# A change to a kernel

A Trainium2 kernel in raw Bass for eight cores. Each change is traced through the code before it is run; then its result is given, and at the end why.

## The inputs

The reference program's inputs, by name, type and shape, before any split over the cores:

~~~text
L0_attn_hidden_states: float32 [8, 2048, 1024]
L0_attn_ln1_g: float32 [1024]
L0_attn_ln1_b: float32 [1024]
L0_attn_ln2_g: float32 [1024]
L0_attn_ln2_b: float32 [1024]
L0_attn_q_U: float32 [1024, 16, 48]
L0_attn_q_V: float32 [16, 48, 64]
L0_attn_q_b: float32 [16, 64]
L0_attn_k_U: float32 [1024, 16, 48]
L0_attn_k_V: float32 [16, 48, 64]
L0_attn_k_b: float32 [16, 64]
L0_attn_v_U: float32 [1024, 16, 48]
L0_attn_v_V: float32 [16, 48, 64]
L0_attn_v_b: float32 [16, 64]
L0_attn_out_U: float32 [1024, 768]
L0_attn_out_V: float32 [768, 1024]
L0_attn_out_b: float32 [1024]
L0_attn_fc1_U: float32 [1024, 512]
L0_attn_fc1_V: float32 [512, 4096]
L0_attn_fc1_b: float32 [4096]
L0_attn_fc2_U: float32 [4096, 512]
L0_attn_fc2_V: float32 [512, 1024]
L0_attn_fc2_b: float32 [1024]
L0_ffn_W_r: float32 [1024, 1024]
L0_ffn_W_k: float32 [1024, 1024]
L0_ffn_W_v: float32 [1024, 1024]
L0_ffn_mu_r: float32 [1024]
L0_ffn_mu_k: float32 [1024]
~~~

## The kernel

This version passes the check below. Parts that the changes do not touch are left out, as marked.

~~~python
import numpy as np
from contextlib import ExitStack
import concourse.bass as bass
import concourse.mybir as mybir
from concourse.bass_utils import run_bass_kernel_spmd
F32 = mybir.dt.float32
BF16 = mybir.dt.bfloat16
AF = mybir.ActivationFunctionType
ALU = mybir.AluOpType
D = 1024
T = 2048
CH = 8
NH = 16
DH = 64
RQ = 48
HQ = 24
NM = 6
VC = 8 * (RQ + 1)
NP = 8
NB = 4
# ... lines 21 to 27 stand in the diff
    a = np.asarray(a)
    assert a.dtype == np.float32, a.dtype
    return a
def feat_chunks(A):
    A = np.ascontiguousarray(_f32(A))
    C, X = A.shape
    return np.ascontiguousarray(A.reshape(C // 128, 128, X).transpose(1, 0, 2).reshape(128, -1))
# ... lines 35 to 40 stand in the diff
        s, p = h % 2, h // 2
        P[64 * s:64 * s + 64, 128 * p + 64 * s:128 * p + 64 * s + width] = blocks[h]
    return P
def prep_host(inputs):
    g = {}
    g["wrT"] = feat_chunks(np.ascontiguousarray(_f32(inputs["L0_ffn_W_r"]).T))
    wk = _f32(inputs["L0_ffn_W_k"]).T.reshape(CH, 128, 4, 256)
    g["wkT"] = np.ascontiguousarray(wk.transpose(1, 2, 0, 3).reshape(128, -1))
    g["wvT"] = feat_chunks(np.ascontiguousarray(_f32(inputs["L0_ffn_W_v"]).T))
    kU = _f32(inputs["L0_attn_k_U"])
    kUT = np.zeros((128, NP, D), np.float32)
    for h in range(NH):
        s, p = h % 2, h // 2
        kUT[64 * s:64 * s + RQ, p, :] = kU[:, h, :].T
    g["kUT"] = kUT.reshape(128, -1)
    qU = _f32(inputs["L0_attn_q_U"])
    g["qU"] = np.ascontiguousarray(
        qU.reshape(CH, 128, NM, 128).transpose(1, 2, 0, 3).reshape(128, -1))
    vU = _f32(inputs["L0_attn_v_U"])
    vUp = np.zeros((128, 2, CH, 8, RQ + 1), np.float32)
    vUp[:, :, :, :, 0:RQ] = vU.reshape(CH, 128, 2, 8, RQ).transpose(1, 2, 0, 3, 4)
    g["vU"] = vUp.reshape(128, -1)
    qV, kV, vV = (_f32(inputs["L0_attn_%s_V" % n]) for n in "qkv")
    qb, kb = _f32(inputs["L0_attn_q_b"]), _f32(inputs["L0_attn_k_b"])
# ... lines 65 to 70 stand in the diff
    g["vVT"] = pair_diag([vVq[h] for h in range(NH)], DH)
    g["outU"] = feat_chunks(inputs["L0_attn_out_U"])
    g["outV"] = feat_chunks(inputs["L0_attn_out_V"])
    g["fc1U"] = feat_chunks(inputs["L0_attn_fc1_U"])
    f1V = _f32(inputs["L0_attn_fc1_V"])
    g["fc1V"] = np.ascontiguousarray(
        f1V.reshape(4, 128, 4, 1024).transpose(1, 2, 0, 3).reshape(128, -1))
# ... lines 78 to 90 left out
    add("b2", vec_cols(inputs["L0_attn_ln2_b"]))
    add("zero", np.zeros((128, 1), np.float32))
    add("one", np.ones((128, 1), np.float32))
    add("eps", np.full((128, 1), EPS, np.float32))
    add("ident", np.eye(128, dtype=np.float32))
    g["smalls"] = np.ascontiguousarray(np.concatenate(cols, axis=1))
# ... lines 97 to 101 left out
    q = np.arange(128)
    addb("tri", (q[None, :] >= q[:, None]).astype(np.float32))
    addb("kb", vec_cols(kb.reshape(-1)))
    qbd = np.zeros((128, NH), np.float32)
    for h in range(NH):
        qbd[64 * (h % 2):64 * (h % 2) + DH, h] = qb[h]
    addb("qbd", qbd)
    pad = np.zeros((128, 32 - HQ), np.float32)
    addb("vpad", pad)
    addb("vb", vec_cols(_f32(inputs["L0_attn_v_b"]).reshape(-1)))
    g["bconsts"] = np.ascontiguousarray(np.concatenate(bcols, axis=1))
    g["bconsts_reg"] = breg
    g["outb_row"] = _f32(inputs["L0_attn_out_b"]).reshape(1, D)
    g["fc2b_row"] = _f32(inputs["L0_attn_fc2_b"]).reshape(1, D)
    return g
class FfnSems:
    def __init__(self, sem, n):
# ... lines 119 to 125 left out
        self.xr = sem(n + "_xr")
# ... lines 127 to 136 left out
def build_program(host):
    nc = bass.Bass("TRN2", target_bir_lowering=False)
    es = ExitStack()
    def sem(name):
        return es.enter_context(nc.semaphore(name))
    x_in = nc.dram_tensor("x_in", [T, D], F32, kind="ExternalInput").ap()
    x_out = nc.dram_tensor("x_out", [T, D], F32, kind="ExternalOutput").ap()
# ... lines 144 to 150 stand in the diff
    room = nc.sbuf_usable_end
    K = 1024
    def place(name, cols, dtype, off):
        n = cols * (4 if dtype == F32 else 2)
        assert off + n <= room, (name, off, n, room)
        return nc.alloc_sbuf_tensor_at(name, [128, cols], dtype, offset=off)
    o = base
    def const(name, cols, dtype):
        nonlocal o
        t = place(name, cols, dtype, o)
        o = (o + cols * (4 if dtype == F32 else 2) + 31) // 32 * 32
        return t
    csts = const("csts", host["smalls"].shape[1], F32)
    bcst = const("bcst", host["bconsts"].shape[1], BF16)
    bo_bc = const("bo_bc", D, F32)
    fb_bc = const("fb_bc", D, F32)
    ident = const("ident", 128, BF16)
    st6 = const("st6", 48, F32)
    mvA, rsA, nmA = const("mvA", 32, F32), const("rsA", 16, F32), const("nmA", 16, F32)
    mvB, vvB, sdB = const("mvB", 32, F32), const("vvB", 32, F32), const("sdB", 32, F32)
    rzB, nnB = const("rzB", 32, F32), const("nnB", 32, F32)
    sdA, sdC, sdD = const("sdA", 16, F32), const("sdC", 16, F32), const("sdD", 16, F32)
# ... lines 173 to 179 stand in the diff
    rq = [const("rq%d" % i, TB // 32, F32) for i in range(2)]
    R = o
    def at(name, cols, dtype, kb):
        return place(name, cols, dtype, R + int(kb * K))
    X = at("X", NT * D, F32, 0)
    f0, f3 = Ffn(), Ffn()
    wk0, wr0, wv0 = at("wk0", CH * D, BF16, 72), at("wr0", CH * D, BF16, 88), at("wv0", CH * D, BF16, 104)
    f0.zT = [at("zTa%d" % i, CH * TB, BF16, 120 + 8 * i) for i in range(2)]
    f0.XR = [at("XRa%d" % i, CH * TB, BF16, 136 + 8 * i) for i in range(2)]
    f0.XK = at("XKa", CH * TB, BF16, 152)
    f0.KA = at("KAa", CH * TB, BF16, 160)
    f0.krl = [at("krla%d" % i, 1024, BF16, 168 + 2 * i) for i in range(2)]
    f0.rt = [at("rta%d" % i, 1024, BF16, 172 + 2 * i) for i in range(2)]
    f0.tt = [at("tta%d" % i, 1024, F32, (176, 180, 192)[i]) for i in range(3)]
    zt = [at("zt%d" % i, D, BF16, 184 + 2 * i) for i in range(4)]
    x1T = [at("x1T%d" % b, CH * TB, BF16, (64, 0, 8, 16)[b]) for b in range(NB)]
    QK = [at("QK%d" % i, 2 * T, BF16, (24, 32, 128, 176)[i]) for i in range(4)]
    QS = [at("QS%d" % j, 2 * TB, BF16, 144 + 2 * j) for j in range(NB)]
    CN = [at("CN%d" % b, 6 * TB, BF16, (40, 48, 56, 160)[b]) for b in range(NB)]
    cs = [at("cs%d" % b, TB, BF16, (46, 54, 62, 166)[b]) for b in range(NB)]
    vU = at("vU", 2 * CH * VC, BF16, 72)
    qU = [at("qU%d" % i, 1024, BF16, (84.5, 184, 186)[i]) for i in range(3)]
# ... lines 202 to 208 stand in the diff
    ctt = [at("ctt%d" % i, TB, F32, 168 + 2 * i) for i in range(2)]
    cb = [at("cb%d" % i, TB, BF16, 172 + i) for i in range(2)]
    Wo = at("Wo", 6 * D, BF16, 0)
    oU = at("oU", CH * 768, BF16, 88)
    AoT = at("AoT", 6 * 768, BF16, 72)
    oB = at("oB", 6 * 128, BF16, 174)
    oVp = [at("oV%d" % i, D, BF16, (100, 102, 64, 66, 68, 70)[i]) for i in range(6)]
    S = [at("S%d" % t, D, F32, kb) for t, kb in enumerate(
# ... lines 217 to 236 left out
    f0.x = lambda t: X[:, D * t:D * (t + 1)]
    f3.x = lambda t: S[t][:, :]
    f0.wk = lambda c, dk: wk0[:, 2048 * (dk // 2) + 256 * c + 128 * (dk % 2):][:, 0:128]
    f0.wr = lambda c: wr0[:, D * c:D * (c + 1)]
    f0.wv = lambda c: wv0[:, D * c:D * (c + 1)]
# ... lines 242 to 244 left out
    with ExitStack() as ps:
        DB = [ps.enter_context(nc.psum_tensor("db%d" % i, [128, 2 * TB], F32)) for i in range(4)]
    with ExitStack() as ps:
        PT = [ps.enter_context(nc.psum_tensor("pt%d" % i, [128, 4 * TB], BF16)) for i in range(4)]
    with ExitStack() as ps:
        SD = ps.enter_context(nc.psum_tensor("sd", [128, 5 * TB], F32))
        CT = ps.enter_context(nc.psum_tensor("ct", [128, TB], F32))
        UB = [ps.enter_context(nc.psum_tensor("ub%d" % i, [128, TB], F32)) for i in range(2)]
# ... lines 253 to 257 left out
    def bsl(name, j0, n):
        off = breg[name] + j0
        return bcst[:, off:off + n]
# ... lines 261 to 264 left out
    d_const, d_bconst = sem("d_const"), sem("d_bconst")
    d_x = [sem("d_x%d" % t) for t in range(7)]
    d_wk = [sem("d_wkp%d" % p) for p in range(4)]
    d_wr, d_wv = sem("d_wr"), sem("d_wv")
    d_sp = [sem("d_sp%d" % b) for b in range(NB)]
    d_tr = [sem("d_tr%d" % i) for i in range(4)]
    d_hV = sem("d_hV")
    d_vU = [sem("d_vU%d" % i) for i in range(2)]
# ... lines 273 to 279 stand in the diff
    reloaded = [48 if t < 7 else 16 for t in range(NT)]
    d_acc = [sem("d_acc%d" % b) for b in range(NB)]
    d_f1U, d_f2V = sem("d_f1U"), sem("d_f2V")
    d_f1V = [sem("d_f1V%d" % q) for q in range(4)]
    d_f2U = [sem("d_f2U%d" % q) for q in range(4)]
    d_tu = [sem("d_tu%d" % i) for i in range(4)]
    d_out = sem("d_out")
    F0, F3 = FfnSems(sem, "f0"), FfnSems(sem, "f3")
    F0.z = sem("f0_z")
# ... lines 289 to 299 left out
    def pe_r(pe, F, f, b, t):
        if t == 0:
            pe.wait_ge(F.xr, b + 1)
# ... lines 303 to 339 left out
    def dve_kv(dve, F, f, b, t):
        n, k = 4 * b + t, len(f.tt)
        if n >= k:
            dve.wait_ge(F.add, n - k + 1)
        dve.wait_ge(F.sig, n + 1)
        dve.scalar_tensor_tensor(f.tt[n % k][:, :], DB[2 * t % 4 + 1][:, :], 0.5, f.rt[t % 2][:, :],
                                 ALU.mult, ALU.mult)._wait_ge(F.v, n + 1).then_inc(F.kv, 1)
# ... lines 347 to 370 left out
    def dve_mix_k(dve, F, f, b, kv=None):
# ... lines 372 to 377 left out
        dve.tensor_tensor(XR[:, :, 1:TB], Z[:, :, 1:TB], Z[:, :, 0:TB - 1],
                          ALU.subtract).then_inc(F.mx, 1)
        m = dve.tensor_tensor(XR[:, :, 0:1], Z[:, :, 0:1], h0, ALU.subtract).then_inc(F.mx, 1)
# ... lines 381 to 383 left out
        if kv:
            dve_kv(dve, F, f, b - 1, kv)
# ... lines 386 to 396 left out
    def dve_mix_r(dve, F, f, b, kv=None):
# ... lines 398 to 403 left out
        if kv:
            dve_kv(dve, F, f, b - 1, kv)
        dve.tensor_tensor(XR[:, :, 1:TB], XR[:, :, 1:TB], Z[:, :, 0:TB - 1],
                          ALU.add)._wait_ge(F.mx, m0 + 8).then_inc(F.mx, 1)
        dve.tensor_tensor(XR[:, :, 0:1], XR[:, :, 0:1], h0,
                          ALU.add)._wait_ge(F.mx, m0 + 9).then_inc(F.xr, 1)
    groups = [("A", 1), ("A", 2), ("B", 0), ("A", 3), ("B", 1), ("B", 2), ("B", 3)]
    def group(kind, b):
        return groups.index((kind, b))
# ... lines 413 to 421 left out
    def act_sd_a(act, b, k=None):
        if b == 0:
            act_sd(act, F0, mvA, sdA, k, k + 1, k + 1)
        else:
            act_sd(act, F0, mvA, sdA, 4 * b, 4 * b + 4, 4 * (group("A", b) + 2))
# ... lines 427 to 445 left out
    def dve_rs_b(dve, b):
        mean = mvB[:, :].rearrange("p (t s) -> p t s", s=2)[:, 4 * b:4 * b + 4, 0]
        dve.reciprocal(two(rzB, b), two(sdB, b))._wait_ge(b_sd, b + 1).then_inc(b_rz, 1)
        dve.scalar_tensor_tensor(two(nnB, b), mean.unsqueeze(1).to_broadcast([128, 2, 4]), -1.0,
                                 two(rzB, b), ALU.mult, ALU.mult)._wait_ge(b_rz, b + 1).then_inc(b_nz, 1)
    def dve_aff1(dve, b):
        for k in range(4):
            dve.wait_ge(d_tr[k], 16 * (group("B", b) + 1))
        for c in range(CH):
            m = dve.tensor_scalar(x1T[b][:, TB * c:TB * (c + 1)], x1T[b][:, TB * c:TB * (c + 1)],
                                  scol("g1", c), scol("b1", c), ALU.mult, ALU.add)
        m.then_inc(b_aff, 1)
# ... lines 458 to 471 left out
    def act_z(act, kind, b, ks):
        g = group(kind, b)
        rs, nm, t0 = (rsA, nmA, 0) if kind == "A" else (rzB, nnB, 16)
        for k in ks:
            t = 4 * b + k
            if g:
                act.wait_ge(d_tr[k], 16 * g)
# ... lines 479 to 486 left out
    def sp_tr(sp, kind, b):
        g = group(kind, b)
        dst = c3(f0.zT[b % 2] if kind == "A" else x1T[b])
        if kind == "A" and b >= 2:
            sp.wait_ge(F0.xr, b - 1)
        if kind == "B" and b:
            sp.wait_ge(d_sp[b // 2 if b == 1 else b - 2], 16)
            sp.wait_ge(F0.z, 4 * group("B", 1 if b == 3 else 0) + 4)
# ... lines 495 to 509 stand in the diff
            "p (k d) -> p k d", d=D)).then_inc(d_sp[b], 16)
    def sp_x(sp, b):
        sp.dma_start(X[:, 4 * D * b:4 * D * (b + 1)].rearrange("p (k d) -> p k d", d=D),
                     rows4(x_in, b)).then_inc(d_x[3 + b], 16)
    def sp_phase0(sp):
        sp.dma_start(csts[:, :], dram["smalls"]).then_inc(d_const, 16)
        for t in range(4):
            sp.dma_start(f0.x(t), x_in[128 * t:128 * (t + 1), :]).then_inc(d_x[t], 16)
        sp_tr(sp, "A", 1)
        sp_x(sp, 2)
        sp_x(sp, 3)
        for b in range(NB - 1):
            if b + 2 < NB:
# ... lines 523 to 529 stand in the diff
        pe.wait_ge(t_id, 1)
        for k in range(4):
            pe_t0(pe, k)
        pe.wait_ge(t_ev, 1)
        pe.wait_ge(d_wk[0], 16)
        for i in range(14):
            pe.matmul(DB[0][:, 0:TB], ident[:, :], wk0[:, 0:TB], start=True, stop=True)
        for b in range(NB):
            for p in range(4):
                if b == 0:
                    pe.wait_ge(d_wk[p], 16)
                pe_k(pe, F0, f0, b, p)
            if b == 0:
                pe.wait_ge(d_wr, 32)
# ... lines 544 to 550 stand in the diff
            for t in range(4):
                if b == NB - 1 and t == 1:
                    pe.wait_ge(u_ev, len(early))
                pe_v(pe, F0, f0, b, t)
    def act_phase0(act):
        for k in range(4):
            act_sd_a(act, 0, k)
# ... lines 558 to 560 left out
        for b in range(NB):
            for p in range(4):
                act_relu(act, F0, f0, b, p)
            if b < NB - 1:
# ... lines 565 to 568 left out
                if b:
                    act_sd_b(act, b - 1)
                    act_z(act, "B", b - 1, range(4))
                act_sig(act, F0, f0, b, 2)
                act_sig(act, F0, f0, b, 3)
            else:
                act_sd_b(act, b - 1)
                act_sig(act, F0, f0, b, 0)
                act_z(act, "B", b - 1, [0, 1])
                act_sig(act, F0, f0, b, 1)
                act_z(act, "B", b - 1, [2, 3])
                act_va(act, 0)
                act_sig(act, F0, f0, b, 2)
# ... lines 582 to 587 stand in the diff
        dve.wait_ge(d_const, 16)
        dve.tensor_copy(ident[:, :], csts[:, sreg["ident"]:sreg["ident"] + 128]).then_inc(t_id, 1)
        for k in range(4):
            dve_stats_a(dve, 0, k)
            if k:
                dve_rs_a(dve, 0, k - 1)
            if k > 1:
# ... lines 595 to 608 left out
        dve_kv(dve, F0, f0, 0, 0)
        for k in range(4):
            dve.wait_ge(d_tr[k], 16 * (group("A", 1) + 1))
        dve_mix_k(dve, F0, f0, 1, kv=1)
        dve_kv(dve, F0, f0, 0, 2)
        dve_mix_r(dve, F0, f0, 1, kv=3)
        for b in range(1, NB - 1):
# ... lines 616 to 620 left out
                    dve_rs_a(dve, b + 1)
                dve_stats_b(dve, b - 1, k)
            dve_rs_b(dve, b - 1)
            dve_kv(dve, F0, f0, b, 0)
            for k in range(4):
                dve.wait_ge(d_tr[k], 16 * (group("A", b + 1) + 1))
            dve_mix_k(dve, F0, f0, b + 1, kv=1)
# ... lines 628 to 637 stand in the diff
                dve_stats_b(dve, b - 1, p)
            if p == 2:
                dve_stats_b(dve, b - 1, 3)
# ... lines 641 to 653 stand in the diff
            dve_unit(dve, u)
        dve_stats_b(dve, NB - 1, 3)
        for u in prelude[2:4]:
            dve_unit(dve, u)
# ... lines 658 to 669 stand in the diff
    def block_units(j):
        return [("K", 0, j), ("Q", 0, j)] + [("V", 0, t) for t in range(4 * j, 4 * j + 4)]
    def matmuls(u):
        return {"Q": CH, "K": CH, "V": CH, "W": 6}.get(u[0], 1)
    def cost(u):
        return {"V": 392, "Wk": 512, "A": 512, "ob": 2400, "bo": 3072, "fb": 3200}.get(u[0], 512) + 6.0
    def room(g, ratio):
# ... lines 677 to 680 left out
    def fill(jobs, first, last, ratio):
        long, short = ([x for x in jobs if (matmuls(x[2]) == 1) == k] for k in (False, True))
        left, cur, i = 0.0, None, 0
        for g in range(first, last + 1):
# ... lines 685 to 690 left out
            while left > 0 or (cur and due <= g) or any(x[1] <= g for x in long):
                if cur is None:
# ... lines 693 to 712 left out
        assert not long and not short and cur is None, (long, short, cur)
# ... lines 714 to 720 left out
    jobs = [j for m in range(1, NM) for j in chunk_jobs(m)]
    jobs += [(STEPS + 2 * (2 * p + h - 8), STEPS + 2 * (2 * p + h - 8) + 3, ("Wk", p, h))
# ... lines 723 to 732 left out
    starts = [(u, True, True) for u in early + prelude] + [
        (u, i == 0, n == matmuls(u)) for s in slots for u, i, n in s]
    on_bank, opened = [None, None], None
    for u, first, last in starts:
        if first:
            if opened is not None:
# ... lines 739 to 750 left out
    u_pe, u_ev = sem("u_pe"), sem("u_ev")
    a_qk, a_exp, a_msk, a_av = sem("a_qk"), sem("a_exp"), sem("a_msk"), sem("a_av")
    c_tr, c_rc, c_mu, c_n = sem("c_tr"), sem("c_rc"), sem("c_mu"), sem("c_n")
    v_one, v_kb, v_b, v_w, v_sc = sem("v_one"), sem("v_kb"), sem("v_b"), sem("v_w"), sem("v_sc")
    f_b2, f_g2 = sem("f_b2"), sem("f_g2")
    def done(*u):
        return unit_no[u] + 1
    def merged_for(n):
        return (1, 2, 3, 5, 6, 7)[n]
    def pe_unit(pe, u, i0=0, i1=None):
        g, n = unit_no[u], matmuls(u)
        if i1 is None:
            i1 = n
        bank, kind = UB[unit_bank[u]], u[0]
        if i0 == 0:
            if unit_prev[u]:
                pe.wait_ge(u_ev, done(*unit_prev[u]))
            elif g == 0:
                pe.wait_ge(F0.relu, 16)
            if g == len(early):
                pe.wait_ge(F0.kv, 16)
        if kind == "G":
            if u[1] == 0:
                pe.wait_ge(d_hV, 32)
            for i in range(4):
                p = 4 * u[1] + i
                m = pe.matmul(bank[:, 128 * i:128 * (i + 1)], kVT[:, 128 * p:128 * (p + 1)],
# ... lines 778 to 786 stand in the diff
                m = pe.matmul(bank[:, 2 * p:2 * p + 2], kbB[:, 128 * p:128 * (p + 1)],
                              bsl("qbd", 2 * p, 2), start=True, stop=True)
        elif kind == "Wk":
            p = u[1]
            if u[2] == 0:
                pe.wait_ge(d_ku[p % 4], 16 * (p // 4 + 1))
                if p == 0:
                    pe.wait_ge(u_ev, done("G", 1))
            for i in range(4):
                c = 4 * u[2] + i
                m = pe.matmul(bank[:, 128 * i:128 * (i + 1)], kUT[p][:, 128 * c:128 * (c + 1)],
                              Gs[:, 128 * p:128 * (p + 1)], start=True, stop=True)
        elif kind in ("Q", "K"):
            n_, j = u[1], u[2]
            if n_ == 0 and i0 == 0:
                pe.wait_ge(b_aff, j + 1)
            if kind == "K":
                if j == 0 and i0 == 0:
                    pe.wait_ge(u_ev, done("Wk", merged_for(n_), 1))
                w, step, w0 = Wk[n_ // 3], 384, 128 * (n_ % 3)
            else:
                if j == 0 and i0 == 0:
                    pe.wait_ge(d_qU[n_ % 3], 16 * (n_ // 3 + 1))
                w, step, w0 = qU[n_ % 3], 128, 0
            for c in range(i0, i1):
                for o in (0, 64):
                    m = pe.matmul(bank[o:o + 64, :], w[:, step * c + w0 + o:step * c + w0 + o + 64],
                                  x1T[j][:, TB * c:TB * (c + 1)], start=c == 0, stop=c == CH - 1)
        elif kind == "V":
            g_, t = u[1], u[2]
            if t == 0 and i0 == 0:
                pe.wait_ge(v_b, g_ + 1)
            w0 = CH * VC * g_
            for c in range(i0, i1):
                for o in (0, 64):
                    x0 = TB * c + 128 * (t % 4) + o
                    m = pe.matmul(bank[o:o + 64, 0:VC], x1T[t // 4][:, x0:x0 + 64],
                                  vU[:, w0 + VC * c:w0 + VC * (c + 1)], start=c == 0, stop=c == CH - 1)
        elif kind == "A":
# ... lines 826 to 832 stand in the diff
                              oU[:, 768 * p + 128 * jc:768 * p + 128 * (jc + 1)],
                              vVT[:, 128 * p:128 * (p + 1)], start=True, stop=True)
        elif kind == "ob":
            for jc in range(6):
                for p in range(NP):
                    m = pe.matmul(bank[:, jc:jc + 1],
                                  oU[:, 768 * p + 128 * jc:768 * p + 128 * (jc + 1)],
                                  bsl("vb", p, 1), start=p == 0, stop=p == NP - 1)
        elif kind == "fb":
            pe.wait_ge(d_f1U, 64)
            pe.wait_ge(f_b2, 3)
            for pc in range(4):
                for c in range(CH):
                    for i, part in enumerate((b2hi, b2lo)):
                        m = pe.matmul(bank[:, pc:pc + 1],
# ... lines 848 to 850 left out
        elif kind == "bo":
            if u[1] == 0:
                pe.wait_ge(d_oV, 96)
                pe.wait_ge(u_ev, done("ob"))
            for jc in range(6):
                for o in (0, 64):
                    m = pe.matmul(bank[o:o + 64, :], oB[:, 128 * jc + o:128 * jc + o + 64],
                                  oVp[jc][:, TB * u[1]:TB * (u[1] + 1)], start=jc == 0, stop=jc == 5)
        else:
            p, h = u[1], u[2]
            for jc in range(i0, i1):
                for o in (0, 64):
                    a0 = 768 * jc + 128 * p + o
                    m = pe.matmul(bank[o:o + 64, :], AoT[:, a0:a0 + 64],
                                  oVp[jc][:, TB * h:TB * (h + 1)], start=jc == 0, stop=jc == 5)
        if i1 == n:
            m.then_inc(u_pe, 1)
    def dve_unit(dve, u):
        g = unit_no[u]
        bank, kind = UB[unit_bank[u]], u[0]
# ... lines 871 to 877 stand in the diff
            p, h = u[1], u[2]
            if p == 4 and h == 0:
                for k in range(4):
                    dve.wait_ge(d_tr[k], 16 * (group("B", NB - 1) + 1))
                dve.wait_ge(F0.add, 16)
            b4 = bank[:, :].rearrange("p (c s e) -> p c s e", s=2, e=64)
            dst = Wk[p // 4][:, 384 * 4 * h:384 * 4 * (h + 1)].rearrange("p (c e) -> p c e", e=384)
            dve.tensor_copy(
                dst[:, :, 96 * (p % 4):96 * (p % 4 + 1)].rearrange("p c (s e) -> p c s e", e=RQ),
                b4[:, :, :, 0:RQ])._wait_ge(u_pe, g + 1)
            wb = WB[p // 4][:, 32 * h:32 * (h + 1)].rearrange("p (c e) -> p c e", e=8)
            m = dve.tensor_copy(wb[:, :, 2 * (p % 4):2 * (p % 4) + 2], b4[:, :, :, RQ])
        elif kind in ("Q", "K"):
            n, j = u[1], u[2]
            if n:
                dve.wait_ge(d_sh[j], 16 * moves(n))
            if kind == "Q":
# ... lines 895 to 901 stand in the diff
                dve.wait_ge(v_one, u[1] + 1)
            dst = VA[u[1]][:, 512 * u[2]:512 * (u[2] + 1)].rearrange("p (h s e) -> p h s e", s=2, e=32)
            vb = bank[:, 0:VC].rearrange("p (h e) -> p h e", e=RQ + 1)
            dve.tensor_copy(dst[:, :, :, 0:HQ], vb[:, :, 0:RQ].rearrange(
                "p h (s e) -> p h s e", e=HQ))._wait_ge(u_pe, g + 1)
            m = dve.tensor_tensor(dst[:, :, :, HQ], vb[:, :, RQ:RQ + 1].to_broadcast([128, 8, 2]),
                                  cc16[:, 8 * u[1]:8 * u[1] + 8].unsqueeze(2).to_broadcast([128, 8, 2]),
                                  ALU.add)
        elif kind == "A":
            dst = AoT[:, 768 * u[1] + 384 * u[2]:768 * u[1] + 384 * (u[2] + 1)]
            m = dve.tensor_copy(dst.rearrange("p (g e) -> p g e", e=HQ),
                                bank[:, :].rearrange("p (g e) -> p g e", e=32)[:, :, 0:HQ])
        elif kind == "ob":
            m = dve.tensor_copy(oB[:, :].rearrange("p (j e) -> p j e", e=128),
                                bank[:, 0:6].unsqueeze(2).to_broadcast([128, 6, 128]))
        elif kind == "fb":
            m = dve.tensor_copy(pbias[:, :], bank[:, 0:4])
        elif kind == "bo":
            if u[1] == 0:
                dve.wait_ge(d_bconst, 48)
            sl = bo_bc[:, TB * u[1]:TB * (u[1] + 1)]
            m = dve.tensor_tensor(sl, bank[:, :], sl, ALU.add)
        else:
            m = dve.tensor_copy(Wo[:, D * u[1] + TB * u[2]:D * u[1] + TB * (u[2] + 1)], bank[:, :])
        m._wait_ge(u_pe, g + 1).then_inc(u_ev, 1)
        if kind == "fb":
            for c in range(CH):
                sl = f1U[:, 512 * c:512 * (c + 1)]
                m = dve.tensor_scalar(sl, sl, scol("g2", c), None, ALU.mult)
            m.then_inc(f_g2, 1)
    def dve_beta(dve, g):
# ... lines 933 to 939 stand in the diff
        v4 = va4(g, j)[:, :, HQ]
        act.activation(v4, v4, AF.Exp, scale=0.125)._wait_ge(
            u_ev, done("V", g, 4 * j + 3)).then_inc(v_w, 1)
    def dve_w(dve, g, j):
        v4 = va4(g, j)
        dve.tensor_tensor(v4[:, :, 0:HQ], v4[:, :, 0:HQ],
                          v4[:, :, HQ:HQ + 1].to_broadcast([128, 64, HQ]),
                          ALU.mult)._wait_ge(v_w, 4 * g + j + 1).then_inc(v_sc, 1)
# ... lines 948 to 955 stand in the diff
        return max(0, i - 4 * j)
    def sd_bank(q, s):
        return (2 * q + s) % 5
    def split(q):
        return q % 2 == 1 or q % 5 == 2
    exps, n = {}, 0
    for q in range(40 * NP):
# ... lines 963 to 966 left out
    def pe_qk(pe, p, j, i):
# ... lines 968 to 978 left out
        for s in range(2):
            b0 = TB * sd_bank(q, s)
            m = pe.matmul(SD[:, b0 + off:b0 + TB],
                          QK[p % 4][64 * s:64 * s + RQ, T + 128 * i:T + 128 * (i + 1)],
                          QK[p % 4][64 * s:64 * s + RQ, TB * j + off:TB * (j + 1)],
# ... lines 984 to 1001 left out
    def dve_mask(dve, p, j, i):
        d = i - 4 * j
        if d >= 0:
            sl = c3(AT[tile_no(p, j, i) % 4])[:, :, 128 * d:128 * (d + 1)]
            dve.tensor_tensor(sl, sl, bsl("tri", 0, 128).unsqueeze(1).to_broadcast([128, 2, 128]),
# ... lines 1007 to 1028 left out
    def dve_inv(dve, k):
        dve.transpose(ctt[k % 2][:, :], CT[:, :])._wait_ge(
            a_av, tile_no(k // 4, k % 4, 4 * (k % 4) + 3) + 1).then_inc(c_tr, 1)
        dve.reciprocal(rq[k % 2][:, :], quarters(ctt[k % 2])[:, :, HQ])._wait_ge(
            c_tr, k + 1).then_inc(c_rc, 1)
    def dve_norm(dve, k):
        p, j = k // 4, k % 4
# ... lines 1036 to 1042 stand in the diff
        dve.transpose(cs[j][:, :], cb[k % 2][:, :])._wait_ge(c_mu, k + 1).then_inc(c_n, 1)
    last_step = [step_of(k // 4, k % 4, 2 * (k % 4) + 1) for k in range(32)]
    def pieces(p):
        out = []
        for q in range(4):
            r0 = 96 * p + HQ * q
            n = min(HQ, 128 - r0 % 128)
# ... lines 1050 to 1061 left out
    def head_rows(n):
        out, r = [], 128 * n
        while r < 128 * (n + 1):
            k = min(RQ - r % RQ, 128 * (n + 1) - r)
            out.append((r // RQ, r % RQ, r % 128, k))
# ... lines 1067 to 1070 left out
    def sp_shift(sp, n, j):
        sp.wait_ge(u_ev, max(done("Q", n, j), done("K", n, j)))
        if n == 0 and j == 0:
            for b in (1, 2):
                sp.wait_ge(d_sp[b], 16)
                sp.wait_ge(F0.z, 4 * group("B", b) + 4)
# ... lines 1077 to 1085 left out
    def sp_phase1(sp):
        for g in range(STEPS * NP + NORM):
            for u, i0, i1 in slots[g] if g < STEPS * NP else []:
# ... lines 1089 to 1095 left out
    def steps():
        for p in range(NP):
# ... lines 1098 to 1103 left out
        before = None
# ... lines 1105 to 1109 left out
            if before:
                pe_av(pe, before[0], before[1], 2 * before[2])
                pe_av(pe, before[0], before[1], 2 * before[2] + 1)
            before = (p, j, n)
        pe_av(pe, before[0], before[1], 2 * before[2])
        pe_av(pe, before[0], before[1], 2 * before[2] + 1)
    v_end = {u[1:]: g for g, s in enumerate(slots) for u, i0, i1 in s if u[0] == "V" and i1 == CH}
# ... lines 1117 to 1123 stand in the diff
                act_w(act, *v)
            act_exp(act, p, j, 2 * n)
            act_exp(act, p, j, 2 * n + 1)
            for v in weighed(g, (99999, 1)):
                act_w(act, *v)
    def dve_ends(dve, g):
        for k in range(32):
# ... lines 1131 to 1136 left out
    v_first = min(g for g, s in enumerate(slots) for u, i0, i1 in s if u[:2] == ("V", 1))
    def dve_phase1(dve):
        for p, j, n in steps():
            g = step_of(p, j, n)
            for u, i0, i1 in slots[g]:
                if i1 == matmuls(u):
                    dve_unit(dve, u)
# ... lines 1144 to 1149 stand in the diff
                dve_aff1(dve, NB - 1)
            dve_mask(dve, p, j, 2 * n)
            dve_mask(dve, p, j, 2 * n + 1)
            dve_norms(dve, g)
            if HS <= g < HS + 8:
                dve_hs(dve, g - HS)
        for g in range(STEPS * NP, STEPS * NP + NORM):
            dve_ends(dve, g)
            dve_norms(dve, g)
    def pool_kut(pool, p):
        pool.dma_start(kUT[p][:, :], dram["kUT"][:, D * p:D * (p + 1)]).then_inc(d_ku[p % 4], 16)
    def pool_qu(pool, n):
# ... lines 1162 to 1169 stand in the diff
        v4 = VA[g][:, :].rearrange("p (t e) -> p t e", e=32)
        act.activation(v4[:, :, HQ:32],
                       bsl("vpad", 0, 32 - HQ).unsqueeze(1).to_broadcast([128, 256, 32 - HQ]),
                       AF.Identity)._wait_ge(F0.r if g == 0 else F0.v, 16).then_inc(v_one, 1)
    def pool_phase0(pool):
        pool.wait_ge(d_x[1], 16)
        for p in range(4):
            pool.dma_start(wk0[:, 2048 * p:2048 * (p + 1)],
                           dram["wkT"][:, 2048 * p:2048 * (p + 1)]).then_inc(d_wk[p], 16)
        for i in range(2):
            pool.dma_start(wr0[:, 4096 * i:4096 * (i + 1)],
                           dram["wrT"][:, 4096 * i:4096 * (i + 1)]).then_inc(d_wr, 16)
        pool.dma_start(X[:, 4 * D:8 * D].rearrange("p (k d) -> p k d", d=D),
                       rows4(x_in, 1)).then_inc(d_x[4], 16)
        for i in range(2):
            pool.dma_start(wv0[:, 4096 * i:4096 * (i + 1)],
                           dram["wvT"][:, 4096 * i:4096 * (i + 1)]).then_inc(d_wv, 16)
        pool.dma_start(bcst[:, :], dram["bconsts"]).then_inc(d_bconst, 16)
        for b in range(NB):
            for t in range(4):
                if b == 2 and t == 0:
                    pool.wait_ge(F0.r, 12)
                    for k in range(4):
# ... lines 1193 to 1209 stand in the diff
    def pool_at(pool, p, i):
        pool.wait_ge(a_qk, 40 * p + i)
    def pool_f1v(pool, q, i):
        pool.dma_start(f1V[q][:, 1024 * i:1024 * (i + 1)],
# ... lines 1214 to 1228 stand in the diff
            pool_qu(pool, n)
            if n == 4:
                pool.wait_ge(u_pe, done("Wk", 7, 1))
                pool.dma_start(vVT[:, :], dram["vVT"]).then_inc(d_hV, 16)
        pool.wait_ge(a_av, 160)
        for i in range(6):
            pool_at(pool, 4, 4 + 2 * i)
            pool.dma_start(oU[:, 1024 * i:1024 * (i + 1)],
                           dram["outU"][:, 1024 * i:1024 * (i + 1)]).then_inc(d_oU, 16)
        for jc in range(2):
            pool_at(pool, 4, 16 + 2 * jc)
            pool.dma_start(oVp[jc][:, :], dram["outV"][:, D * jc:D * (jc + 1)]).then_inc(d_oV, 16)
        for i in range(4):
            pool_at(pool, 4, 20 + 2 * i)
            pool.dma_start(f1U[:, 1024 * i:1024 * (i + 1)],
                           dram["fc1U"][:, 1024 * i:1024 * (i + 1)]).then_inc(d_f1U, 16)
        pool.wait_ge(u_pe, done("Q", NM - 1, 0))
        for jc in range(2, 6):
            pool_at(pool, 5, 2 * jc)
            pool.dma_start(oVp[jc][:, :], dram["outV"][:, D * jc:D * (jc + 1)]).then_inc(d_oV, 16)
        pool.wait_ge(u_pe, done("Q", NM - 1, NB - 1))
        for i in range(4):
            pool_at(pool, 6, 8 + 3 * i)
            pool_f1v(pool, 0, i)
        for t in range(NT - 1):
            pool_at(pool, 7, 2 + 2 * t)
# ... lines 1255 to 1300 left out
    def pe_job(pe, u):
        if job_prev[u]:
            pe.wait_ge(*job_out(job_prev[u]))
        elif u[0] == "OP":
# ... lines 1305 to 1308 left out
            if u[1] == 3:
                pe.wait_ge(u_ev, NU)
        bank, kind = DB[job_db[u]], u[0]
        if kind == "OP":
            t = u[1]
            b = t // 4
            if t % 4 == 0:
                pe.wait_ge(d_pk[b], 16 * packs(NP))
            if t == 0:
                pe.wait_ge(u_ev, NU)
            for i in range(6):
                for h in range(2):
                    m = pe.matmul(bank[:, TB * h:TB * (h + 1)],
# ... lines 1322 to 1325 left out
        elif kind == "F":
# ... lines 1327 to 1332 left out
            for h in range(2):
                pc = 2 * u[2] + h
                for c in range(CH):
                    m = pe.matmul(bank[:, TB * h:TB * (h + 1)],
# ... lines 1337 to 1339 left out
        elif kind == "H":
# ... lines 1341 to 1345 left out
            for e in range(2):
                ic = 2 * i + e
                for pc in range(4):
                    m = pe.matmul(bank[:, TB * e:TB * (e + 1)],
# ... lines 1350 to 1352 left out
        else:
# ... lines 1354 to 1359 left out
            for p2 in range(4):
                for h in range(2):
                    m = pe.matmul(bank[:, TB * h:TB * (h + 1)],
# ... lines 1363 to 1456 left out
    def dve_hs(dve, t):
        if t == 0:
            dve.wait_ge(u_ev, done("bo", 1))
# ... lines 1460 to 1515 left out
    def pool_reload(pool, t):
        if t == 0:
            pool.wait_ge(u_ev, done("ob"))
        if t == 9:
            for j in range(NB):
                pool.wait_ge(d_sh[j], 16 * moves(NM))
# ... lines 1522 to 1542 left out
    def pool_f2u(pool, q):
# ... lines 1544 to 1546 left out
        for i in range(8):
            pool.dma_start(f2U[q][:, 512 * i:512 * (i + 1)],
                           dram["fc2U"][:, 4096 * q + 512 * i:4096 * q + 512 * (i + 1)]).then_inc(
                               d_f2U[q], 16)
    def pool_phase2(pool):
# ... lines 1552 to 1563 left out
        for i in range(4):
            pool.dma_start(f2V[:, D * i:D * (i + 1)], dram["fc2V"][:, D * i:D * (i + 1)]).then_inc(d_f2V, 16)
# ... lines 1566 to 1571 left out
        for i in range(2):
            pool.dma_start(wk3[i][:, :], dram["wkT"][:, 4 * D * i:4 * D * (i + 1)]).then_inc(d_wk[i], 16)
        pool.wait_ge(m_h, 32)
        for i in range(2):
            pool.dma_start(wr3[i][:, :], dram["wrT"][:, 4 * D * i:4 * D * (i + 1)]).then_inc(d_wr, 16)
        pool.wait_ge(m_h, 64)
        for i in range(2):
            pool.dma_start(wv3[i][:, :], dram["wvT"][:, 4 * D * i:4 * D * (i + 1)]).then_inc(d_wv, 16)
# ... lines 1580 to 1588 left out
    def dve_last(dve):
# ... lines 1590 to 1602 left out
        for h in range(2):
            sl = slice(TB * h, TB * (h + 1))
            dve.scalar_tensor_tensor(f3.tt[1][:, sl], DB[3][:, sl], 0.5, f3.rt[1][:, sl], ALU.mult,
                                     ALU.mult)._wait_ge(e_v, h + 1).then_inc(e_kv, 1)
            dve.tensor_tensor(S[15][:, sl], S[15][:, sl], f3.tt[1][:, sl],
# ... lines 1608 to 1635 left out
    def dve_phase3(dve):
        for b in range(NB):
# ... lines 1638 to 1648 left out
            if b < NB - 1:
                for t in range(4):
                    dve_kv(dve, F3, f3, b, t)
# ... lines 1652 to 1656 left out
    def sp_phase3(sp):
        for b in range(NB):
            if b < NB - 1:
                if b == 0:
                    sp.wait_ge(m_a, 64)
                else:
                    sp.wait_ge(F3.xr, b)
# ... lines 1664 to 1711 left out
def kernel(**inputs):
# ... lines 1713 to 1716 left out
    for c in range(8):
        m = {k: host[k] for k in WTENSORS}
        m["x_in"] = np.ascontiguousarray(x[c])
        in_maps.append(m)
    res = run_bass_kernel_spmd(nc, in_maps, core_ids=list(range(8)))
    return np.stack([np.asarray(res.results[c]["x_out"]) for c in range(8)], axis=0)
~~~

## The check

Each version is built for the chip and then run in the instruction-level simulator with its race detector on. The run must end, and the outputs must be finite and agree with the reference within bounds. A version can fail by a data race, a semaphore race, a deadlock, NaN or inf, wrong values, a read of memory that it has not written, or a refusal by the build. The simulator fills memory that was never written with NaN and refuses most reads of bytes that still belong to an earlier tile.

## Change 1, to the kernel above

~~~diff
--- before.py
+++ after.py
@@ -21,7 +21,7 @@
 TB = 512
 NT = 16
 EPS = 1e-5
-WTENSORS = ["wrT", "wkT", "wvT", "kUT", "qU", "vU", "qVTb", "kVT", "vVT",
+WTENSORS = ["wrT", "wkT", "wvT", "kUT", "qU", "vU", "qVTb", "kVT", "vVT", "qVP",
             "outU", "outV", "fc1U", "fc1V", "fc2U", "fc2V",
             "smalls", "bconsts", "outb_row", "fc2b_row"]
 def _f32(a):
@@ -35,6 +35,8 @@
 def vec_cols(v):
     v = _f32(v).reshape(-1)
     return np.ascontiguousarray(v.reshape(-1, 128).T)
+def first_pair(n):
+    return 128 * n // (2 * RQ)
 def pair_diag(blocks, width):
     P = np.zeros((128, NP * 128), np.float32)
     for h in range(NH):
@@ -65,6 +67,14 @@
     g["kVT"] = pair_diag([kV[h].T for h in range(NH)], RQ)
     g["qVTb"] = pair_diag([np.concatenate([qV[h].T, qb[h][:, None]], axis=1) for h in range(NH)],
                           RQ + 1)
+    qVP = np.zeros((128, 2 * NM, 128), np.float32)
+    for n in range(NM):
+        for i in range(2):
+            for h in range(2 * first_pair(n) + 2 * i, 2 * first_pair(n) + 2 * i + 2):
+                for r in range(RQ):
+                    if 128 * n <= RQ * h + r < 128 * (n + 1):
+                        qVP[64 * (h % 2):64 * (h % 2) + DH, 2 * n + i, RQ * h + r - 128 * n] = qV[h, r]
+    g["qVP"] = qVP.reshape(128, -1)
     vVq = np.zeros((NH, DH, DH), np.float32)
     for i in range(2):
         vVq[:, :, 32 * i:32 * i + HQ] = vV[:, HQ * i:HQ * (i + 1), :].transpose(0, 2, 1)
@@ -144,7 +154,6 @@
     dram = {}
     for name in WTENSORS:
         dram[name] = nc.dram_tensor(name, list(host[name].shape), F32, kind="ExternalInput").ap()
-    kbs = nc.dram_tensor("kbs", [NH * RQ], F32, kind="Internal").ap()
     xs = nc.dram_tensor("xs", [T, D], F32, kind="Internal").ap()
     sreg, breg = host["smalls_reg"], host["bconsts_reg"]
     base = (nc.sbuf_base + 31) // 32 * 32
@@ -173,7 +182,7 @@
     mvC, rsC, nmC = const("mvC", 32, F32), const("rsC", 16, F32), const("nmC", 16, F32)
     mvD, rsD, nmD = const("mvD", 32, F32), const("rsD", 16, F32), const("nmD", 16, F32)
     halo = [const("halo%d" % i, CH, BF16) for i in range(2)]
-    kbp, kbq, cc16 = const("kbp", NP, F32), const("kbq", NM, F32), const("cc16", NH, F32)
+    b2t, kbq, cc16 = const("b2t", CH, F32), const("kbq", NM, F32), const("cc16", NH, F32)
     WB = [const("WB%d" % i, CH * 8, BF16) for i in range(2)]
     pbias = const("pbias", 4, F32)
     b2hi, b2lo = const("b2hi", CH, BF16), const("b2lo", CH, BF16)
@@ -202,7 +211,7 @@
     Wk = [at("Wk%d" % i, CH * 384, BF16, (120, 188)[i]) for i in range(2)]
     VA = [at("VA%d" % i, NT * 512, BF16, 88 + 16 * i) for i in range(2)]
     kUT = [at("kUT%d" % p, D, BF16, (126, 142, 128, 130, 126, 142, 194, 174)[p]) for p in range(NP)]
-    kbB = at("kbB", NP * 128, BF16, 132)
+    kbB, qVP = at("kbB", NP * 128, BF16, 132), at("qVP", 2 * NM * 128, BF16, 120)
     kVT, qVTb = at("kVT", 1024, BF16, 136), at("qVTb", 1024, BF16, 138)
     Gs, vVT = at("Gs", 1024, BF16, 140), at("vVT", 1024, BF16, 194)
     AT = [at("AT%d" % i, 1024, BF16, 152 + 2 * i) for i in range(4)]
@@ -273,7 +282,6 @@
     d_qU = [sem("d_qU%d" % i) for i in range(3)]
     d_ku = [sem("d_ku%d" % p) for p in range(4)]
     d_sh = [sem("d_sh%d" % j) for j in range(NB)]
-    d_kb = sem("d_kb")
     d_oU, d_oV = sem("d_oU"), sem("d_oV")
     d_pk = [sem("d_pk%d" % b) for b in range(NB)]
     d_s = d_ku + d_qU + [sem("d_s%d" % t) for t in range(7, NT)]
@@ -495,15 +503,6 @@
         for k in range(4):
             sp.wait_ge(F0.z, 4 * g + k + 1)
             sp.dma_start_transpose(dst[:, :, 128 * k:128 * (k + 1)], zt[k][:, :]).then_inc(d_tr[k], 16)
-    def sp_kbias(sp):
-        sp.wait_ge(u_ev, done("kb"))
-        for s in range(2):
-            sp.dma_start(kbs.rearrange("(p s r) -> s r p", s=2, r=RQ)[s],
-                         kbp[64 * s:64 * s + RQ, :],
-                         allow_slow_non_contiguous=True).then_inc(d_kb, 16)
-        sp.wait_ge(d_kb, 32)
-        sp.dma_start(kbq[:, :], kbs.rearrange("(m r) -> r m", r=128),
-                     allow_slow_non_contiguous=True).then_inc(d_kb, 16)
     def sp_spill(sp, b):
         sp.wait_ge(F0.add, 4 * b + 4)
         sp.dma_start(rows4(xs, b), X[:, 4 * D * b:4 * D * (b + 1)].rearrange(
@@ -523,7 +522,6 @@
                 sp_tr(sp, "A", b + 2)
             sp_spill(sp, b)
             sp_tr(sp, "B", b)
-        sp_kbias(sp)
         sp_shift(sp, 0, 0)
         sp_tr(sp, "B", NB - 1)
     def pe_phase0(pe):
@@ -544,7 +542,7 @@
             for t in range(4):
                 pe_r(pe, F0, f0, b, t)
                 if b == NB - 1:
-                    for u in early[3 * t:3 * t + 3]:
+                    for u in early[(0, 2, 5, 9)[t]:(2, 5, 9, 12)[t]]:
                         pe_unit(pe, u)
             if b == 0:
                 pe.wait_ge(d_wv, 32)
@@ -582,6 +580,7 @@
                 act_sig(act, F0, f0, b, 3)
         act_sd_b(act, NB - 1)
         act_z(act, "B", NB - 1, range(4))
+        act_w(act, 0, 0)
         act_va(act, 1)
     def dve_phase0(dve):
         dve.memset(halo[0][:, :], 0.0).then_inc(F0.hz, 1)
@@ -628,10 +627,6 @@
             dve_kv(dve, F0, f0, b, 2)
             dve_mix_r(dve, F0, f0, b + 1, kv=3)
         b = NB - 1
-        dve.wait_ge(d_bconst, 16)
-        dve.tensor_copy(kbB[:, :].rearrange("p (g e) -> p g e", e=128),
-                        bsl("kb", 0, NP).unsqueeze(2).to_broadcast([128, NP, 128]))._wait_ge(
-                            F0.xr, 4).then_inc(v_kb, 1)
         for p in range(4):
             dve_sq(dve, F0, f0, b, p)
             if p < 3:
@@ -641,13 +636,13 @@
         dve_rs_b(dve, b - 1)
         for i, u in enumerate(early):
             dve_unit(dve, u)
-            if i in (3, 6):
-                dve_aff1(dve, i // 3 - 1)
+            if i in (3, 8):
+                dve_aff1(dve, i // 8)
         dve_aff1(dve, b - 1)
         for t in range(4):
+            dve_kv(dve, F0, f0, b, t)
             if t == 3:
                 dve_beta(dve, 0)
-            dve_kv(dve, F0, f0, b, t)
             if t:
                 dve_stats_b(dve, b, t - 1)
         for u in prelude[:2]:
@@ -658,12 +653,12 @@
         dve_rs_b(dve, NB - 1)
         for u in prelude[4:]:
             dve_unit(dve, u)
-        dve_w(dve, 0, 0)
     F0.hz = sem("f0_hz")
     STEPS = 20
     def step_of(p, j, n):
         return STEPS * p + j * (j + 1) + n
-    early = [("G", 0), ("G", 1), ("kb",), ("cc",)] + [("Wk", p, h) for p in range(4) for h in range(2)]
+    early = [("G", 0), ("G", 1), ("kb",), ("Wk", 0, 0), ("Wk", 0, 1), ("cc",)] + [
+        ("Wk", p, h) for p in range(1, 4) for h in range(2)]
     prelude = [("K", 0, 0), ("Q", 0, 0)] + [("V", 0, t) for t in range(4)]
     slots = [[] for _ in range(STEPS * NP)]
     RATIO = (1.4, 1.18, 1.15, 1.15, 1.1, 1.09, 1.08, 1.05)
@@ -778,9 +773,11 @@
                               qVTb[:, 128 * p:128 * (p + 1)], start=True, stop=True)
         elif kind == "kb":
             pe.wait_ge(d_bconst, 16)
-            for p in range(NP):
-                m = pe.matmul(bank[:, p:p + 1], qVTb[:, 128 * p:128 * (p + 1)], bsl("kb", p, 1),
-                              start=True, stop=True)
+            pe.wait_ge(d_hV, 48)
+            for n_ in range(NM):
+                for i in range(2):
+                    m = pe.matmul(bank[:, n_:n_ + 1], qVP[:, 128 * (2 * n_ + i):128 * (2 * n_ + i + 1)],
+                                  bsl("kb", first_pair(n_) + i, 1), start=i == 0, stop=i == 1)
         elif kind == "cc":
             pe.wait_ge(v_kb, 1)
             for p in range(NP):
@@ -826,7 +823,7 @@
             jc = u[1]
             if jc == 0 and u[2] == 0:
                 pe.wait_ge(d_oU, 96)
-                pe.wait_ge(d_hV, 48)
+                pe.wait_ge(d_hV, 64)
             for i in range(4):
                 p = 4 * u[2] + i
                 m = pe.matmul(bank[:, 128 * i:128 * (i + 1)],
@@ -871,7 +868,7 @@
         if kind == "G":
             m = dve.tensor_copy(Gs[:, TB * u[1]:TB * (u[1] + 1)], bank[:, :])
         elif kind == "kb":
-            m = dve.tensor_copy(kbp[:, :], bank[:, 0:NP])
+            m = dve.tensor_copy(kbq[:, :], bank[:, 0:NM])
         elif kind == "cc":
             m = dve.tensor_copy(cc16[:, :], bank[:, 0:NH])
         elif kind == "Wk":
@@ -895,7 +892,7 @@
                 m = dve.tensor_copy(QS[j][:, 0:TB], bank[:, :])
             else:
                 if n == 0 and j == 0:
-                    dve.wait_ge(d_kb, 48)
+                    dve.wait_ge(u_ev, done("kb"))
                 m = dve.tensor_scalar(QS[j][:, TB:2 * TB], bank[:, :], kbq[:, n:n + 1], None, ALU.add)
         elif kind == "V":
             if u[2] == 0:
@@ -933,7 +930,7 @@
         dve.wait_ge(u_ev, done("Wk", 4 * g + 3, 1))
         v4 = vU[:, CH * VC * g:CH * VC * (g + 1)].rearrange("p (c h e) -> p c h e", h=8, e=RQ + 1)
         dve.tensor_copy(v4[:, :, :, RQ], WB[g][:, :].rearrange("p (c h) -> p c h", h=8))._wait_ge(
-            d_vU[g], 16).then_inc(v_b, 1)
+            d_vU[g], 64 if g else 16).then_inc(v_b, 1)
     def va4(g, j):
         return VA[g][:, 2048 * j:2048 * (j + 1)].rearrange("p (t e) -> p t e", e=32)
     def act_w(act, g, j):
@@ -948,8 +945,8 @@
     def dve_b2(dve):
         b2 = csts[:, sreg["b2"]:sreg["b2"] + CH]
         dve.tensor_copy(b2hi[:, :], b2).then_inc(f_b2, 1)
-        dve.tensor_tensor(kbp[:, :], b2, b2hi[:, :], ALU.subtract)._wait_ge(f_b2, 1).then_inc(f_b2, 1)
-        dve.tensor_copy(b2lo[:, :], kbp[:, :])._wait_ge(f_b2, 2).then_inc(f_b2, 1)
+        dve.tensor_tensor(b2t[:, :], b2, b2hi[:, :], ALU.subtract)._wait_ge(f_b2, 1).then_inc(f_b2, 1)
+        dve.tensor_copy(b2lo[:, :], b2t[:, :])._wait_ge(f_b2, 2).then_inc(f_b2, 1)
     def tile_no(p, j, i):
         return 40 * p + 2 * j * (j + 1) + i
     def diag(j, i):
@@ -1036,7 +1033,7 @@
         dve.tensor_tensor(quarters(cb[k % 2]), quarters(ctt[k % 2]),
                           rq[k % 2][:, :].unsqueeze(2).to_broadcast([128, TB // 32, 32]),
                           ALU.mult)._wait_ge(c_rc, k + 1).then_inc(c_mu, 1)
-        if k == 0:
+        if k == 1:
             dve.wait_ge(d_sp[3], 16)
         if p:
             dve.wait_ge(d_pk[j], 16 * packs(p))
@@ -1117,7 +1114,6 @@
     def weighed(g, lag):
         return [(u[0], u[1] // 4) for u, e in v_end.items() if u[1] % 4 == 3 and e + lag[u[0]] == g]
     def act_phase1(act):
-        act_w(act, 0, 0)
         for p, j, n in steps():
             g = step_of(p, j, n)
             for v in weighed(g, (1, 99999)):
@@ -1144,6 +1140,8 @@
             dve_ends(dve, g)
             for v in weighed(g, (1, 2)):
                 dve_w(dve, *v)
+            if g == 0:
+                dve_w(dve, 0, 0)
             if g == v_first - 1:
                 dve_beta(dve, 1)
             if g == 3:
@@ -1162,8 +1160,9 @@
         if n >= 3:
             pool.wait_ge(u_pe, done("Q", n - 3, NB - 1))
         pool.dma_start(qU[n % 3][:, :], dram["qU"][:, 1024 * n:1024 * (n + 1)]).then_inc(d_qU[n % 3], 16)
-    def pool_vu(pool, g):
-        sl = slice(CH * VC * g, CH * VC * (g + 1))
+    def pool_vu(pool, g, i=None):
+        w0, n = CH * VC * g, CH * VC
+        sl = slice(w0, w0 + n) if i is None else slice(w0 + n // 4 * i, w0 + n // 4 * (i + 1))
         pool.dma_start(vU[:, sl], dram["vU"][:, sl]).then_inc(d_vU[g], 16)
     def act_va(act, g):
         act.wait_ge(d_bconst, 16)
@@ -1193,17 +1192,22 @@
                         pool.wait_ge(d_tr[k], 16 * (group("A", 3) + 1))
                     pool.dma_start(qVTb[:, :], dram["qVTb"]).then_inc(d_hV, 16)
                     pool.dma_start(kVT[:, :], dram["kVT"]).then_inc(d_hV, 16)
+                    pool.dma_start(qVP[:, :], dram["qVP"]).then_inc(d_hV, 16)
                     pool_kut(pool, 0)
                     pool_kut(pool, 1)
                 if b == 3 and t == 0:
                     pool.wait_ge(F0.xr, 4)
                     pool_kut(pool, 2)
                     pool_kut(pool, 3)
+                    pool.wait_ge(d_bconst, 16)
+                    pool.tensor_copy(kbB[:, :].rearrange("p (g e) -> p g e", e=128),
+                                     bsl("kb", 0, NP).unsqueeze(2).to_broadcast(
+                                         [128, NP, 128])).then_inc(v_kb, 1)
                     pool.wait_ge(F0.k, 16)
                     for k in range(4):
                         pool.wait_ge(d_tr[k], 16 * (group("B", 2) + 1))
+                    pool_vu(pool, 0)
                     pool_qu(pool, 0)
-                    pool_vu(pool, 0)
                 if b < NB - 1 and t == 0:
                     pool.wait_ge(F0.xk, b + 2)
                 pool_add(pool, F0, f0, b, t)
@@ -1214,15 +1218,20 @@
                        dram["fc1V"][:, 4096 * q + 1024 * i:4096 * q + 1024 * (i + 1)]).then_inc(d_f1V[q], 16)
     def pool_phase1(pool):
         pool.wait_ge(F0.add, 16)
+        for k in range(4):
+            pool.wait_ge(d_tr[k], 16 * (group("B", NB - 1) + 1))
         pool.dma_start(rows4(xs, NB - 1), X[:, 4 * D * (NB - 1):4 * D * NB].rearrange(
             "p (k d) -> p k d", d=D)).then_inc(d_sp[NB - 1], 16)
-        for k in range(4):
-            pool.wait_ge(d_tr[k], 16 * (group("B", NB - 1) + 1))
-        pool_qu(pool, 1)
-        pool_qu(pool, 2)
+        for n in (1, 2):
+            pool_at(pool, 0, 4 + 8 * (n - 1))
+            pool_qu(pool, n)
         for p in range(4, 8):
+            pool_at(pool, 0, 18 + 4 * (p - 4))
             pool_kut(pool, p)
-        pool_vu(pool, 1)
+        for i in range(4):
+            pool_at(pool, 1, 4 + 6 * i)
+            pool_vu(pool, 1, i)
+        pool_at(pool, 1, 30)
         pool.dma_start(bo_bc[:, :], dram["outb_row"].partition_broadcast(128)).then_inc(d_bconst, 16)
         pool.dma_start(fb_bc[:, :], dram["fc2b_row"].partition_broadcast(128)).then_inc(d_bconst, 16)
         for n in range(3, NM):
~~~

### Trace

1. Diff in order.
- `WTENSORS`, `first_pair`, `prep_host`: new input `qVP`, [128, 1536].
- `kbs` and `kbp` go; `b2t` (CH floats) takes the place of `kbp` (NP floats, also 8).
- `qVP` placed at 120 KiB, bf16.
- `d_kb` and `sp_kbias` removed, with the call.
- `early` reordered and sliced (0,2,5,9,12); `dve_aff1` at i = 3 and 8.
- `act_w(0,0)` moves into `act_phase0`; `dve_w(0,0)` to step 0; `dve_beta(0)` after `dve_kv` t=3.
- `kbB` copy moves from DVE to Pool.
- `kb` unit: 12 matmuls from `qVP`, new wait `d_hV` 48; the `vVT` wait goes 48 to 64; the `kbq` eviction is direct.
- `d_vU[1]` becomes four DMAs, wait 64; `d_sp[3]` wait moves to k == 1.
- Pool: third DMA on `d_hV`, phase 1 loads paced by `pool_at`.

2. Does `first_pair` cover each chunk of 128 rows? n=0: pair 0, rows 0..127 lie in heads 0..2, pairs 0 and 1. n=2: 256//96 = 2, rows 256..383 lie in heads 5..7, pairs 2 and 3. n=5: 640//96 = 6, rows 640..767 lie in pairs 6 and 7. Column `2n+i` of `qVP` pairs with `bsl("kb", first_pair+i)`, and partition `64*(h%2)+d` matches the layout of `kb` in columns of 128. The arithmetic is sound.

3. PSUM of the `kb` unit: columns n_ = 0..5, each opened with start and closed with the next matmul. A start clears bits over the bank, but earlier columns are finished and no data is cleared. `kbq` reads `bank[:, 0:NM]`, six columns written. Closed.

4. `qVP` takes 1536 × 2 = 3072 bytes, 120 to 123 KiB. It lies inside `zTa0` (120..128) and `Wk[0]` (120..126). Who reads `zTa0` last? Block 2 mixes into XR; the DMA follows `pool.wait_ge(F0.r, 12)`, which covers block 2's r stage, and the A3 transposes. `kUT[0]` at 126 in the same `zTa0` is loaded next under the same waits. The halo's handling stands in left-out lines, so only the printed waits are claimed.

5. Does a `Wk[0]` eviction overwrite `qVP` before `kb` has read it? `early` is G0, G1, kb, Wk00, ... The Wk00 copy carries `_wait_ge(u_pe, g + 1)`. The TensorE page of the Trainium skill says matmuls start and complete in program order, so the Wk00 count implies that kb's matmuls finished. This reuse is ordered.

6. `kbB` on Pool: SBUF source and destination, so no PSUM operand. Pool waits `F0.xr` 4 before writing 132..134 inside `zTa1`, and `d_bconst` 16 before reading `bcst`. PE's `cc` waits `v_kb` 1. Does cc wait on something behind it? Pool reaches the copy after `pool_add` of block 2, whose inputs do not depend on `early`. That closes.

7. `act_w(0,0)` waits for V 0,3's eviction on `u_ev`. That eviction needs `v_one` 1 from `act_va(0)`, issued earlier on ScalarE, and `v_b` 1 from `dve_beta(0)`, now after `dve_kv` t=3 and still before the prelude evictions. `act_va(1)` comes after, needed only by V 1 units. No circle shows.

8. `d_sp[3]` wait at k == 1: `cs[0]` is at 46, in X block 2 (32..48); `cs[1]` at 54 is in block 3. For k = 0, `dve_inv` waits on `a_av`, which follows the scores from `QK`, filled by `sp_shift(0,0)` after its waits on `d_sp[1]` and `d_sp[2]`. Block 3's spill is now issued after the B3 transposes, so `d_sp[3]` also implies that z has read it.

9. `d_vU[1]`: four DMAs of 16 and a wait of 64, the whole total. For g = 0 one DMA and 16. Both waits need every increment issued, so no ambiguity there. `d_bconst`: the first DMA is alone on the semaphore when 16 is waited for, and Pool itself waits 16 before the later two, then 48 is the full total.

10. Now `d_hV`. Pool issues three DMAs back to back:
`pool.dma_start(qVTb[:, :], dram["qVTb"]).then_inc(d_hV, 16)`, `kVT` likewise, and the new `qVP` likewise. No wait stands between them. The waiting lines on PE are, in `G`: `if u[1] == 0: pe.wait_ge(d_hV, 32)`, which the diff does not touch, and in `kb`: `pe.wait_ge(d_hV, 48)`.
Before the change only two DMAs were in flight, so 32 meant both had landed. Now the possible total is 48. Can 32 arrive with `kVT` or `qVTb` still moving? `qVTb` 16 plus `qVP` 16 makes 32, as do partial counts such as 16 + 10 + 6. The DMA page of the Trainium skill says that two DMAs through the same engine are not ordered in completion and that, with two in flight on one semaphore, a later one's increments can fill an earlier one's wait. Issue order on the Pool queue does not close it.

11. Does another line close it for G0? PE's other wait there is `F0.relu` 16, raised by ScalarE over block 3; it says nothing of these DMAs. Pool never waits on `d_hV`, and the kb wait of 48 comes after both G units. G0 reads `kVT` and `qVTb` directly, so its wait can be met by different increments, and its reads are not ordered after the two loads. The fault follows from the structure, whatever the timing.

12. Remaining places. The `vVT` wait of 64 is the full total and its DMA follows `u_pe` of Wk 7,1, after the 48 was seen: sound. Pool pacing: `qU[1]` waits `a_qk` 4; the earliest slot of a Q 1 unit depends on `chunk_jobs`, left out, so no deadlock can be claimed. `b2t` replaces `kbp` with the same size.

13. Weighing: the numerics, the `qVP` overlay and the moved waits hold on the printed lines. The fault is the untouched `wait_ge(d_hV, 32)` with three DMAs now counting on `d_hV`. It exists on every schedule as an ambiguous wait and is met at G0, before any later stage. The associated data race on `kVT` is the consequence of the same count. The forecast is that the race detector reports the semaphore first.

Verdict before the run: it fails with a semaphore race (chance of passing: 7 in 100).

### Result

The version failed with a semaphore race.

~~~text
SemaphoreRace: PE (I-975) waits for semaphore $123 d_hV >= 32, which can be met by Pool (I-10200) (incremented it to 16), Pool (I-10201) (incremented it to 32) and also by Pool (I-10201) (incremented it to 32), Pool (I-10202) (incremented it to 48): on hardware the wait may pass after either.
~~~

## Trying a fix

Steps 10 and 11 found this: I-975 is G0's `d_hV` wait for 32, and I-10200, I-10201 and I-10202 are the loads of `qVTb`, `kVT` and the added `qVP`. The wait must demand the full 48; that needs no further semaphore, and `kb` asks for 48 anyway.

~~~diff
--- before.py
+++ after.py
@@ -767,5 +767,5 @@
         if kind == "G":
             if u[1] == 0:
-                pe.wait_ge(d_hV, 32)
+                pe.wait_ge(d_hV, 48)
             for i in range(4):
                 p = 4 * u[1] + i
~~~

Three loads of 16 give exactly 48, so all three have landed when G0 starts. Pool issues them together without waiting for G0, so no circle arises. The `vVT` increment to 64 follows `u_pe` of Wk 7,1, hence follows this wait. The remaining risk is a second fault hidden so far, in the overlay of `qVP` on `zTa0` or in the paced Pool loads, whose slots rest on left-out lines. Chance of passing: 87 in 100.

The patched version passed the check.

The patched version passed, which confirms the count for the check; it was not run on a chip. The patch cures the fault, since G0 starts only after all three loads. It gives up one overlap: G0 also waits for `qVP`, which only `kb` reads, and the wait for 48 in `kb` adds nothing now. A semaphore of its own for `qVP`, waited for in `kb`, would keep that overlap, with G0's wait at 32 and the `vVT` wait back at 48; no run tested it.

## Why change 1 failed

The deciding rule is in the Trainium skill's page on DMA: completion is not ordered between DMAs, and the engine increments of a later one can fill the count that a wait meant for an earlier one. A wait on a shared DMA semaphore is therefore safe here only at the full total of the loads in flight. Before the change 32 was that total, and this alone protected G0's reads of `kVT` and `qVTb`.

A chip could be harmed: G0 might multiply stale `kVT` or `qVTb` bytes. Not run.

The trace in hindsight. The forecast was right. Step 10 decided it, and step 11 removed the other ordering candidates that it weighed, `F0.relu` and the wait for 48 in `kb`.

Step 4 rested partly on left-out halo lines and step 12 on the left-out `chunk_jobs`; both said so. The patched version differs from the failing one only in the wait, so its pass settles, for the check, the open doubts on the `qVP` overlay and the `pool_at` pacing, and agrees with what steps 6 and 8 concluded on the Pool `kbB` copy and the moved `d_sp[3]` wait. The data race on `kVT` named in step 13 would follow from the same wait; the check reported none in the patched version.

To carry over. When a change adds a DMA to a semaphore that other DMAs already count on, recheck every existing wait on it, including those outside the diff: a wait on a DMA count is sound only if no DMA beyond those it is meant for can be issued on that semaphore before they have landed.
